# A change to a kernel

A Trainium2 kernel in raw Bass. Each change is traced through the code before it is run; then its result is given, and at the end why.

## The inputs

From the reference program:

~~~python
kernel_name = 'mk_seq_preln_d2_jaxref_r8_19a43b'
~~~

The reference program's inputs, by name, type and shape:

~~~text
L0_attn_x: float32 [1, 2048, 128]
L0_attn_Wq: float32 [128, 128]
L0_attn_Wk: float32 [128, 128]
L0_attn_Wv: float32 [128, 128]
L0_attn_Wproj: float32 [128, 128]
L0_attn_alpha_raw: float32 [16]
L0_attn_beta_raw: float32 [16]
L0_ffn_gate_w: float32 [8, 128]
L0_ffn_w1: float32 [8, 128, 256]
L0_ffn_w2: float32 [8, 256, 128]
L0_ffn_w3: float32 [8, 128, 256]
L1_attn_Wq: float32 [128, 1024]
L1_attn_bq: float32 [1024]
L1_attn_Wk: float32 [128, 64]
L1_attn_bk: float32 [64]
L1_attn_Wv: float32 [128, 64]
L1_attn_bv: float32 [64]
L1_attn_Wo: float32 [1024, 128]
L1_attn_bo: float32 [128]
L1_ffn_W1: float32 [128, 512]
L1_ffn_b1: float32 [512]
L1_ffn_W2: float32 [512, 128]
L1_ffn_b2: float32 [128]
~~~

## The kernel

This version passes the check below. Parts that the changes do not touch are left out, as marked.

~~~python
from contextlib import ExitStack
import concourse.bass as bass
from concourse import mybir
ALU = mybir.AluOpType
ACT = mybir.ActivationFunctionType
AX = mybir.AxisListType
F32 = mybir.dt.float32
F16 = mybir.dt.float16
P = 128
T = 2048
NT = T // P
NB = 4
BT = T // NB
TPB = NT // NB
HEADS = 16
DH = P // HEADS
SUB = NT
NSUB = T // SUB
RG = 4
NRG = NSUB // RG
SLOTS = 4
EXPERTS, HID, TOPK = 8, 256, 2
DK = 64
FF = 512
KT = T // P
QPIECE = 8
STEPS = KT // 2
MSPLIT = 64.0
EPS = 1e-5
MAX_CHUNKS = [2, 2, 3, 3, 3, 3, 0, 0]
FREE = {"y_ready": 2, "act1_ready": 2, "hid_ready": 2, "down_added": 3, "p_ready": 2, "pv_done": 4,
          "pool_acc": 7, "keysum_ready": 1, "mx_free": 2, "o_saved": 1, "wo_ready": 1, "wo_added": 1,
          "ff_ready": 4, "fo_added": 2, "m_psum": 16}
class Steps:
    def __init__(self, engine, sem):
        self.engine, self.sem, self.count = engine, sem, 0
    def __call__(self, instruction):
        instruction.then_inc(self.sem, 1)
        self.count = self.count + 1
        self.engine.wait_ge(self.sem, self.count)
def build(nc, io, out):
    with ExitStack() as ctx:
        def sb(name, shape, dt=F32, scope=ctx):
            return scope.enter_context(nc.sbuf_tensor(name, shape, dt))
        def sem(name):
            return ctx.enter_context(nc.semaphore(name))
        x = sb("x", [P, NT, P])
        xn = sb("xn", [P, NT, P])
        xnT = sb("xnT", [P, T])
# ... lines 50 to 54 left out
        ident = sb("ident", [P, P])
# ... lines 56 to 58 left out
        negmask = sb("negmask", [P, RG, P])
        eye4 = sb("eye4", [P, RG, P])
        ones = sb("ones", [P, 1])
        zeros16 = sb("zeros16", [DK, BT], F16)
        minus_half = sb("minus_half", [P, NT])
        earlier = sb("earlier", [P, EXPERTS, EXPERTS])
        wqkv = sb("wqkv", [P, 3 * P])
# ... lines 66 to 68 left out
        wq = sb("wq", [P, HEADS * DK])
        bq = sb("bq", [DK, HEADS])
# ... lines 71 to 90 left out
        sub = sa_("sub", [P, SLOTS, RG, 3 * P])
# ... lines 92 to 97 left out
        kprod = [kv[:, :, :],
                 sub[:, :, :, :].rearrange("p b g c -> p (b g c)")[:, 0:NT * 2 * P].rearrange("p (i c) -> p i c", i=NT)]
# ... lines 100 to 113 left out
        khh = sb("khh", [P, T], F16)
        klm = sb("klm", [DK + 2, T], F16)
        vt = sb("vt", [P, KT, DK])
        qhl = sb("qhl", [P, HEADS, BT], F16)
        qhm = sb("qhm", [DK + 2, HEADS, BT], F16)
        pr = sb("pr", [P, 4, 2, BT])
        acc = sb("acc", [P, 2, BT])
# ... lines 121 to 127 left out
        ps = ctx.enter_context(nc.psum_tensor("ps", [P, 8, BT], F32))
        def bank(b):
            return ps[:, b, :]
        MX, OB, SM = 4, 6, 7
        small16 = ps[:, SM, :].bitcast(F16)
        scratch = nc.dram_tensor("scratch", [T, 3 * P], F32, kind="Internal").ap()
        (x_in, w_in, consts, pool_step, dve_step, xn_ready, xnT_psum, xnT_ready, var_ready, rstd_ready,
         ab_exp, qkv_psum, qkv_ready, kss_ready, krn_ready, kn_ready, solved, scratch_out, qk_ready, qdots_ready,
         qprod_ready, qprod_used, kprod_ready, kk_summed, sub_zeroed, qo_psum, qo_sbuf, a_psum, a_masked, a_ready, m_psum, m_ready, y_psum, y_ready, proj_psum, x_added,
         gate_psum, shift_ready, gate_exp, up_psum, gt_psum, act1_ready, hid_ready, down_psum, down_added,
         kp_psum, kh_ready, kl_ready, vp_psum, v_ready, bo_added, q_psum, qh_ready, ql_ready, qm_copied,
         st_ready, p_ready, pv_done, pool_acc, keysum_ready, mx_ready, mx_free,
         max_step, rowmax_ready, tr_ready, t2_ready, o_saved, den_ready, den_read, wo_ready, wo_added,
         b2_added, ff_psum, ff_ready, fo_psum, fo_added, y_out, klm_ones) = (sem(n) for n in """
            x_in w_in consts pool_step dve_step xn_ready xnT_psum xnT_ready var_ready rstd_ready ab_exp
            qkv_psum qkv_ready kss_ready krn_ready kn_ready solved scratch_out qk_ready qdots_ready qprod_ready qprod_used kprod_ready kk_summed sub_zeroed qo_psum qo_sbuf a_psum
            a_masked a_ready m_psum m_ready y_psum y_ready proj_psum x_added gate_psum shift_ready gate_exp
            up_psum gt_psum act1_ready hid_ready down_psum down_added kp_psum kh_ready kl_ready vp_psum v_ready
            bo_added q_psum qh_ready ql_ready qm_copied st_ready p_ready pv_done pool_acc
            keysum_ready mx_ready mx_free max_step rowmax_ready tr_ready t2_ready o_saved den_ready den_read
            wo_ready wo_added b2_added ff_psum ff_ready fo_psum fo_added y_out klm_ones""".split())
        sub_in = [sem(f"sub_in{b}") for b in range(SLOTS)]
# ... lines 150 to 165 left out
        UP = 2 * NB
        NCH = TPB * NB
        ADDS = STEPS - 1
        def pieces(i):
            n = 1 + sum(-(-j // QPIECE) for j in range(1, i))
            return [(n + k, s, min(s + QPIECE, i)) for k, s in enumerate(range(0, i, QPIECE))]
        @block.sync
        def _(sp):
            sp.dma_start(x[:, :, :], xv).then_inc(x_in, 16)
            scr = scratch.rearrange("(p i) c -> p i c", p=P)
            for b in range(NB):
                rows = slice(TPB * b, TPB * (b + 1))
                sp.wait_ge(solved, TPB * (b + 1))
                sp.dma_start(scr[:, rows, :], ukk[:, rows, :, :].rearrange("p i a c -> p i (a c)")
                             ).then_inc(scratch_out, 16)
            sp.wait_ge(scratch_out, 16 * NB)
            sp.wait_ge(sub_zeroed, 1)
            groups = scratch.rearrange("(q g i) c -> q i g c", g=RG, i=SUB)
            with sp.Fori(0, NRG // SLOTS) as it:
# ... lines 185 to 190 left out
            def load_expert(e, s):
                loaded = ew_in[s]
                sp.dma_start(ew1[:, s, :], io["ew1"][bass.ds(e, 1)].rearrange("o d h -> (o d) h")).then_inc(loaded, 16)
                sp.dma_start(ew3[:, s, :], io["ew3"][bass.ds(e, 1)].rearrange("o d h -> (o d) h")).then_inc(loaded, 16)
                sp.dma_start(ew2[:, s, :, :],
                             io["ew2"][bass.ds(e, 1)].rearrange("o (j p) c -> (o p) j c", p=P)).then_inc(loaded, 16)
# ... lines 197 to 207 left out
        def _(pool):
            pool.sem_inc(pool_acc, FREE["pool_acc"])
# ... lines 210 to 223 left out
            for g in range(RG):
                nc.gpsimd.tensor_scalar(negmask[:, g, :], mask[:, :], -1.0, None, ALU.mult)
            nc.gpsimd.memset(ones[:, :], 1.0)
            nc.gpsimd.memset(zeros16[:, :], 0.0)
            nc.gpsimd.memset(yT[:, 0, :], 0.0)
            nc.gpsimd.memset(minus_half[:, :], -0.5)
            step(nc.gpsimd.memset(earlier[:, :, :], 1.0))
# ... lines 231 to 233 left out
            def rsqrt_rows(k):
                pool.wait_ge(var_ready, k)
                nc.gpsimd.tensor_tensor(rstd[:, :], var[:, :], minus_half[:, :],
                                        ALU.pow).then_inc(rstd_ready, 1)
            pool.wait_ge(consts, 1)
            rsqrt_rows(1)
            def query_keys(i):
                if i > 2:
                    pool.wait_ge(qdots_ready, i - 2)
                nc.gpsimd.tensor_tensor(qk[i % 2][:, 0:i, :], kaq[:, i, 1, :].unsqueeze(1).broadcast_to([P, i, P]),
                                        ukk[:, 0:i, 2, :], ALU.mult).then_inc(qk_ready, 1)
            def weigh_updates(i):
                pool.wait_ge(qdots_ready, i)
                pool.wait_ge(solved, i)
                for n, s0, s1 in pieces(i):
                    if n > 2:
                        pool.wait_ge(qprod_used, n - 2)
                    for a in range(2):
                        last = nc.gpsimd.tensor_tensor(
                            qprod[:, n % 2, 0:s1 - s0, a, :].rearrange("p s (h d) -> p s h d", d=DH),
                            ukk[:, s0:s1, a, :].rearrange("p s (h d) -> p s h d", d=DH),
                            qdots[:, i % 2, s0 * HEADS:s1 * HEADS].rearrange("p (s h) -> p s h", h=HEADS).unsqueeze(3)
                            .broadcast_to([P, s1 - s0, HEADS, DH]), ALU.mult)
                    last.then_inc(qprod_ready, 1)
            pool.wait_ge(kn_ready, 1)
            query_keys(1)
            for i in range(1, SUB):
                if i < SUB - 1:
                    query_keys(i + 1)
                weigh_updates(i)
            pool.wait_ge(solved, SUB)
            nc.gpsimd.memset(sub[:, :, :, :], 0.0).then_inc(sub_zeroed, 1)
            with pool.Fori(0, NRG // SLOTS) as it:
                for b in range(SLOTS):
                    pool.wait_ge(a_masked, (it * SLOTS + b) * 2 + 2)
                    nc.gpsimd.tensor_tensor(amat[:, b, :, :], amat[:, b, :, :], eye4[:, :, :],
                                            ALU.add).then_inc(a_ready, 1)
            rsqrt_rows(2)
            rsqrt_rows(3)
            pool.wait_ge(rstd_ready, 3)
            nc.gpsimd.memset(klm[DK:DK + 2, :], 1.0).then_inc(klm_ones, 1)
            pool.wait_ge(klm_ones, 1)
            nc.gpsimd.memset(klm[DK:DK + 1, :], MSPLIT).then_inc(klm_ones, 1)
            pool.wait_ge(klm_ones, 2)
            pool.wait_ge(xn_ready, 3 * NB)
            nc.gpsimd.tensor_tensor(x[:, :, :], x[:, :, :], bo[:, :].unsqueeze(1).broadcast_to([P, NT, P]),
                                    ALU.add).then_inc(bo_added, 1)
            with pool.Fori(0, NB) as qb:
                for h in range(HEADS):
                    pool.wait_ge(qh_ready, qb * HEADS + h + 1)
                    nc.gpsimd.tensor_tensor(qhm[0:DK, h, :], qhl[0:DK, h, :], zeros16[:, :],
                                            ALU.add).then_inc(qm_copied, 1)
                with pool.Fori(0, HEADS) as h:
                    u = qb * HEADS + h
                    for j in range(1, ADDS + 1):
                        pool.wait_ge(p_ready, u * STEPS + j + 1 + FREE["p_ready"])
                        if j == 1:
                            pool.wait_ge(keysum_ready, u + FREE["keysum_ready"])
                            first = pr[:, 0, :, :]
                        else:
                            pool.wait_ge(pool_acc, u * ADDS + j - 1 + FREE["pool_acc"])
                            first = acc[:, :, :]
                        nc.gpsimd.tensor_tensor(acc[:, :, :], first, pr[:, j % 4, :, :],
                                                ALU.add).then_inc(pool_acc, 1)
            rsqrt_rows(4)
            pool.wait_ge(xn_ready, 4 * NB)
            nc.gpsimd.tensor_tensor(x[:, :, :], x[:, :, :], b2[:, :].unsqueeze(1).broadcast_to([P, NT, P]),
                                    ALU.add).then_inc(b2_added, 1)
        @block.scalar
        def _(act):
            act.sem_inc(act1_ready, FREE["act1_ready"])
            act.sem_inc(p_ready, FREE["p_ready"])
# ... lines 306 to 311 left out
            def copy_xnT(k, b):
                act.wait_ge(xnT_psum, NB * (k - 1) + b + 1)
                nc.scalar.activation(xnT[:, BT * b:BT * (b + 1)], bank(b), ACT.Copy).then_inc(xnT_ready, 1)
# ... lines 315 to 322 left out
            for i in range(SUB):
                act.wait_ge(qo_psum, i + 1)
                if i > 0:
                    act.wait_ge(qprod_used, pieces(i)[-1][0])
                    nc.scalar.activation(yT[:, i, :], ps[:, 2 * (i % 2), 0:P], ACT.Copy)
                nc.scalar.activation(qT[:, i, :], ps[:, 2 * (i % 2) + 1, 0:P], ACT.Copy).then_inc(qo_sbuf, 1)
            for b in range(NB):
                copy_xnT(2, b)
            act.wait_ge(shift_ready, 1)
            nc.scalar.activation(probs[:, :, :], probs[:, :, :], ACT.Exp).then_inc(gate_exp, 1)
            with act.Fori(0, EXPERTS) as e:
                for n in range(UP):
                    act.wait_ge(up_psum, e * UP + n + 1)
                    act.wait_ge(hid_ready, e * UP + n - 1 + FREE["hid_ready"])
                    nc.scalar.activation(act1[:, n % 2, :], bank(2 * (n % 2)), ACT.Silu).then_inc(act1_ready, 1)
            for b in range(NB):
                copy_xnT(3, b)
            for b in range(NB):
                act.wait_ge(kp_psum, b + 1)
                nc.scalar.activation(khh[:, BT * b:BT * (b + 1)], bank(b), ACT.Identity,
                                     bias=bk2[:, 0:1]).then_inc(kh_ready, 1)
            def save_output(u):
                act.wait_ge(pv_done, (u + 1) * STEPS + FREE["pv_done"])
                act.wait_ge(wo_ready, u + FREE["wo_ready"])
                nc.scalar.activation(osb[:, :], bank(OB), ACT.Copy).then_inc(o_saved, 1)
            def exps(u, prev, nxt):
                for j in range(STEPS):
                    act.wait_ge(st_ready, u * STEPS + j + 1)
                    act.wait_ge(pv_done, u * STEPS + j - 3 + FREE["pv_done"])
                    if j < 4:
                        act.wait_ge(pool_acc, u * ADDS - 3 + j + FREE["pool_acc"])
                    else:
                        act.wait_ge(pool_acc, u * ADDS + max(1, j - 4) + FREE["pool_acc"])
                    nc.scalar.activation(pr[:, j % 4, :, :], ps[:, 2 * (j % 2):2 * (j % 2) + 2, :],
                                         ACT.Exp).then_inc(p_ready, 1)
                    if j == 0 and prev:
                        save_output(u - 1)
                if not nxt:
                    save_output(u)
            with act.Fori(0, NB) as qb:
                for k in range(HEADS // 2):
                    act.wait_ge(q_psum, qb * (HEADS // 2) + k + 1)
                    for half in range(2):
                        rows = slice(DK * half, DK * (half + 1))
                        h = 2 * k + half
                        nc.scalar.activation(qhl[0:DK, h, :], ps[rows, k % 4, :], ACT.Identity,
                                             bias=bq[:, h:h + 1]).then_inc(qh_ready, 1)
                exps(qb * HEADS, False, True)
                with act.Fori(1, HEADS - 1) as h:
                    exps(qb * HEADS + h, True, True)
                exps(qb * HEADS + HEADS - 1, True, False)
            for b in range(NB):
                copy_xnT(4, b)
            with act.Fori(0, NB // 2) as it:
                for s in range(2):
                    for j in range(FF // P):
                        act.wait_ge(ff_psum, (it * 2 + s) * (FF // P) + j + 1)
                        nc.scalar.activation(ffT[:, s, j, :], bank(j), ACT.Relu,
                                             bias=b1[:, j:j + 1]).then_inc(ff_ready, 1)
        @block.vector
        def _(dve):
            V = nc.vector
# ... lines 385 to 388 left out
            dve.sem_inc(mx_free, FREE["mx_free"])
# ... lines 390 to 392 left out
            def layernorm(k):
                step(V.tensor_reduce(row_sum[:, :], x[:, :, :], AX.X, ALU.add))
                step(V.tensor_scalar(mean[:, :], row_sum[:, :], 1.0 / P, None, ALU.mult))
                step(V.tensor_tensor(xn[:, :, :], x[:, :, :], mean[:, :].unsqueeze(2).broadcast_to([P, NT, P]),
                                     ALU.subtract))
                step(V.tensor_tensor(work[:, :, :], xn[:, :, :], xn[:, :, :], ALU.mult))
                step(V.tensor_reduce(row_sum[:, :], work[:, :, :], AX.X, ALU.add))
                V.tensor_scalar(var[:, :], row_sum[:, :], 1.0 / P, EPS, ALU.mult, ALU.add).then_inc(var_ready, 1)
                dve.wait_ge(rstd_ready, k)
                for b in range(NB):
                    t = slice(TPB * b, TPB * (b + 1))
                    V.tensor_tensor(xn[:, t, :], xn[:, t, :], rstd[:, t].unsqueeze(2).broadcast_to([P, TPB, P]),
                                    ALU.mult).then_inc(xn_ready, 1)
# ... lines 406 to 433 left out
            step(V.tensor_tensor(heads(kaq[:, :, 0, :]), heads(kn), per_head(ab[:, 0, :]), ALU.mult))
            V.tensor_copy(ukk[:, :, 1, :], kaq[:, :, 0, :]).then_inc(solved, 1)
            dve.wait_ge(solved, 1)
            def key_dots(i):
                row = kaq[:, i, 0, :].unsqueeze(1).broadcast_to([P, i, P])
                step(V.tensor_tensor(prod1[:, 0:i, :], row, ukk[:, 0:i, 2, :], ALU.mult))
                step(V.tensor_reduce(dots[:, 0:i * HEADS], prod1[:, 0:i, :].rearrange("p s (h d) -> p (s h) d", d=DH),
                                     AX.X, ALU.add))
            def products(i, s0, s1):
                for a in range(2):
                    last = V.tensor_tensor(heads(kprod[i % 2][:, s0:s1, a * P:(a + 1) * P]),
                                           heads(ukk[:, s0:s1, a, :]),
                                           dots[:, s0 * HEADS:s1 * HEADS].rearrange("p (s h) -> p s h", h=HEADS)
                                           .unsqueeze(3).broadcast_to([P, s1 - s0, HEADS, DH]), ALU.mult)
                last.then_inc(kprod_ready, 1)
            key_dots(1)
            for i in range(1, SUB):
# ... lines 451 to 454 left out
                V.tensor_reduce(qdots[:, i % 2, 0:i * HEADS],
                                qk[i % 2][:, 0:i, :].rearrange("p s (h d) -> p (s h) d", d=DH), AX.X,
                                ALU.add).then_inc(qdots_ready, 1)
                if i < SUB - 1:
                    dve.wait_ge(kprod_ready, 2 * i - 1)
                    key_dots(i + 1)
                    products(i + 1, 0, i)
                dve.wait_ge(kk_summed, i)
                own = ukk[:, i, 0:2, :].rearrange("p a c -> p (a c)")
                V.tensor_tensor(own, own, ps[:, 4 + i % 2, 0:2 * P], ALU.subtract).then_inc(solved, 1)
                dve.wait_ge(solved, i + 1)
            V.memset(mst[:, 0, :], 0.0).then_inc(m_ready, 1)
            def mask_transitions(c, b, half):
                dve.wait_ge(a_psum, c + 1)
                two = slice(2 * half, 2 * half + 2)
                V.tensor_tensor(amat[:, b, two, :], ps[:, b % 2, :].rearrange("p (g c) -> p g c", g=RG)[:, two, :],
                                negmask[:, 0:2, :], ALU.mult).then_inc(a_masked, 1)
            def add_outputs(c, b):
                dve.wait_ge(y_psum, c + 1)
                cols = yT[:, :, bass.ds(c * RG, RG)].rearrange("p i g -> p g i")
                V.tensor_tensor(cols, ps[:, 4 + b % 2, 0:RG * SUB].rearrange("p (g i) -> p g i", g=RG), cols,
                                ALU.add).then_inc(y_ready, 1)
            def states(c, b, first, last):
                for g in range(RG):
                    dve.wait_ge(m_psum, c * RG + g + 1 + FREE["m_psum"])
                    V.tensor_tensor(mst[:, (g + 1) % RG, :], ps[:, 2 + b % 2, g * P:(g + 1) * P], mask[:, :],
                                    ALU.mult).then_inc(m_ready, 1)
                    if g == 0 and not first:
                        add_outputs(c - 1, (b - 1) % SLOTS)
                    if g >= 2 and not last:
                        mask_transitions(c + 2, (b + 2) % SLOTS, g - 2)
# ... lines 486 to 523 left out
            def add_expert(e, b):
                n = e * NB + b
                dve.wait_ge(down_psum, n + 1)
                dve.wait_ge(down_added, n + FREE["down_added"])
                for t in range(TPB):
                    i = TPB * b + t
                    last = V.scalar_tensor_tensor(x[:, i, :], ps[:, 4 + b % 2, t * P:(t + 1) * P],
                                                  gatew[:, i, bass.ds(e, 1)], x[:, i, :], ALU.mult, ALU.add)
                last.then_inc(down_added, 1)
# ... lines 533 to 552 left out
            def chunk_max(u, m):
                dve.wait_ge(mx_ready, u * NCH + m + 1)
                V.tensor_reduce(cmax[:, m // NB, m % NB:m % NB + 1], bank(MX + m % 2), AX.X,
                                ALU.max).then_inc(mx_free, 1)
            def split_max(u):
                dve.wait_ge(mx_free, (u + 1) * NCH + FREE["mx_free"])
                V.tensor_reduce(nmax[:, :], cmax[:, :, :], AX.X, ALU.max, negate=True).then_inc(max_step, 1)
                dve.wait_ge(max_step, u * 2 + 1)
                V.tensor_scalar(m16[:, :, 0], nmax[:, :], 1.0 / MSPLIT, None, ALU.mult).then_inc(max_step, 1)
                dve.wait_ge(max_step, u * 2 + 2)
                V.scalar_tensor_tensor(m16[:, :, 1], m16[:, :, 0], -MSPLIT, nmax[:, :], ALU.mult,
                                       ALU.add).then_inc(rowmax_ready, 1)
            def place_max(u, h):
                dve.wait_ge(tr_ready, u + 1)
                V.tensor_copy(qhm[DK:DK + 2, bass.ds(h, 1), :].rearrange("p o c -> p (o c)"),
                              small16[DK:DK + 2, 0:BT]).then_inc(t2_ready, 1)
            def finish_sum(u):
                dve.wait_ge(pool_acc, (u + 1) * ADDS + FREE["pool_acc"])
                V.tensor_tensor(keysum[:, :], acc[:, 0, :], acc[:, 1, :], ALU.add).then_inc(keysum_ready, 1)
            def read_denominator(u):
                dve.wait_ge(den_ready, u + 1)
                V.reciprocal(rden[:, :], ps[:, SM, 0:TPB]).then_inc(den_read, 1)
            def add_head(u, qb):
                dve.wait_ge(wo_ready, u + 1 + FREE["wo_ready"])
                dve.wait_ge(wo_added, u + FREE["wo_added"])
                dve.wait_ge(den_read, u + 1)
                for t in range(TPB):
                    row = x[:, bass.ds(qb * TPB + t, 1), :].rearrange("p o c -> p (o c)")
                    last = V.scalar_tensor_tensor(row, ps[:, SM, t * P:(t + 1) * P], rden[:, t:t + 1], row, ALU.mult,
                                                  ALU.add)
                last.then_inc(wo_added, 1)
            def head(u, qb, h, prev, nxt):
                m = 0
                for j in range(STEPS):
                    if nxt:
                        for _ in range(MAX_CHUNKS[j]):
                            chunk_max(u + 1, m)
                            m += 1
                    if j == 1 and prev:
                        finish_sum(u - 1)
                    if j == 3 and prev:
                        read_denominator(u - 1)
                    if j == 4 and prev:
                        add_head(u - 1, qb)
                    if j == 6 and nxt:
                        split_max(u + 1)
                    if j == 7 and nxt:
                        place_max(u + 1, h + 1)
                if not nxt:
                    finish_sum(u)
                    read_denominator(u)
                    add_head(u, qb)
            dve.wait_ge(bo_added, 1)
            with dve.Fori(0, NB) as qb:
                for k in range(HEADS // 2):
                    dve.wait_ge(qh_ready, qb * HEADS + 2 * k + 2)
                    for half in range(2):
                        rows = slice(DK * half, DK * (half + 1))
                        h = 2 * k + half
                        V.scalar_tensor_tensor(qhl[DK:2 * DK, h, :], ps[rows, k % 4, :], bq[:, h:h + 1],
                                               qhl[0:DK, h, :], ALU.add, ALU.subtract).then_inc(ql_ready, 1)
                u0 = qb * HEADS
                for m in range(NCH):
                    chunk_max(u0, m)
                split_max(u0)
                place_max(u0, 0)
                head(u0, qb, 0, False, True)
                with dve.Fori(1, HEADS - 1) as h:
                    head(u0 + h, qb, h, True, True)
                head(u0 + HEADS - 1, qb, HEADS - 1, True, False)
            dve.wait_ge(wo_added, NB * HEADS + FREE["wo_added"])
            layernorm(4)
            dve.wait_ge(b2_added, 1)
            with dve.Fori(0, NB // 2) as it:
                for s in range(2):
                    dve.wait_ge(fo_psum, it * 2 + s + 1)
                    t = bass.ds((it * 2 + s) * TPB, TPB)
                    V.tensor_tensor(x[:, t, :], ps[:, 4 + s, :].rearrange("p (t c) -> p t c", t=TPB), x[:, t, :],
                                    ALU.add).then_inc(fo_added, 1)
        @block.tensor
        def _(pe):
            mm = nc.tensor.matmul
            pe.sem_inc(m_psum, FREE["m_psum"])
            pe.sem_inc(pv_done, FREE["pv_done"])
            pe.sem_inc(wo_ready, FREE["wo_ready"])
            def transpose_xn(k, b):
                pe.wait_ge(xn_ready, NB * (k - 1) + b + 1)
                for t in range(TPB):
                    last = nc.tensor.transpose(ps[:, b, t * P:(t + 1) * P], xn[:, TPB * b + t, :], ident[:, :])
                last.then_inc(xnT_psum, 1)
            def tile(i):
                return xnT[:, i * P:(i + 1) * P]
# ... lines 645 to 648 left out
            for b in range(NB):
                pe.wait_ge(xnT_ready, b + 1)
                for i in range(TPB * b, TPB * (b + 1)):
                    if i >= 4:
                        pe.wait_ge(qkv_ready, i - 3)
                    mm(ps[:, 4 + i % 4, 0:3 * P], tile(i), wqkv[:, :], start=True, stop=True).then_inc(qkv_psum, 1)
            def sum_products(i):
                if i > 2:
                    pe.wait_ge(solved, i - 1)
                for s in range(i):
                    if s == 0 and i > 1:
                        pe.wait_ge(kprod_ready, 2 * i - 2)
                    if s == i - 1:
                        pe.wait_ge(kprod_ready, 2 * i - 1)
                    last = mm(ps[:, 4 + i % 2, 0:2 * P], ident[:, :], kprod[i % 2][:, s, :], start=(s == 0),
                              stop=(s == i - 1))
                last.then_inc(kk_summed, 1)
            def sum_updates(i):
                o_bank, q_bank = ps[:, 2 * (i % 2), 0:P], ps[:, 2 * (i % 2) + 1, 0:P]
                if i < 2:
                    pe.wait_ge(xnT_ready, NB)
                else:
                    pe.wait_ge(qo_sbuf, i - 1)
                mm(q_bank, kaq[:, i, 1, :], ident[:, :], start=True, stop=(i == 0)).then_inc(qo_psum, 1)
                for n, s0, s1 in pieces(i):
                    pe.wait_ge(qprod_ready, n)
                    for s in range(s0, s1):
                        mm(o_bank, qprod[:, n % 2, s - s0, 0, :], ident[:, :], start=(s == 0), stop=(s == i - 1))
                        last = mm(q_bank, qprod[:, n % 2, s - s0, 1, :], neg_ident[:, :], start=False,
                                  stop=(s == i - 1))
                    last.then_inc(qprod_used, 1)
# ... lines 680 to 685 left out
            def operand(b, g, k):
                return sub[:, b, g, k * P:(k + 1) * P]
            def transitions(c, b, gs):
                for g in gs:
                    last = mm(ps[:, b % 2, g * P:(g + 1) * P], operand(b, g, 1), operand(b, g, 2), start=True,
                              stop=True)
                if gs[-1] == RG - 1:
                    last.then_inc(a_psum, 1)
            def additions(b, gs):
                for g in gs:
                    mm(ps[:, 2 + b % 2, g * P:(g + 1) * P], operand(b, g, 2), operand(b, g, 0), start=(g == 0),
                       stop=False, skip_group_check=True)
# ... lines 698 to 735 left out
            def expert_down(e, b, s):
                n = e * NB + b
                pe.wait_ge(hid_ready, n * 2 + 2 + FREE["hid_ready"])
                pe.wait_ge(down_added, n - 1 + FREE["down_added"])
                for t in range(TPB):
                    for j in range(HID // P):
                        last = mm(ps[:, 4 + b % 2, t * P:(t + 1) * P], hidT[:, b % 2, j, t * P:(t + 1) * P],
                                  ew2[:, s, j, :], start=(j == 0), stop=(j == HID // P - 1))
                last.then_inc(down_psum, 1)
# ... lines 745 to 761 left out
            for b in range(NB):
                pe.wait_ge(xnT_ready, 2 * NB + b + 1)
                mm(bank(b), wk2[:, :, :].rearrange("p a d -> p (a d)"), xnT[:, BT * b:BT * (b + 1)], start=True,
                   stop=True).then_inc(kp_psum, 1)
            for n in range(2):
                for t in range(8):
                    last = mm(ps[:, 4 + n, t * DK:(t + 1) * DK], tile(8 * n + t), wv[:, :], start=True, stop=True)
                last.then_inc(vp_psum, 1)
            pe.wait_ge(kl_ready, NB)
            pe.wait_ge(v_ready, 2)
            pe.wait_ge(klm_ones, 2)
            def scores(u, h, j, a):
                keys = slice((2 * j + a) * P, (2 * j + a + 1) * P)
                dst = bank(2 * (j % 2) + a)
                pe.wait_ge(p_ready, u * STEPS + j - 1 + FREE["p_ready"])
                mm(dst, khh[:, keys], qhl[:, bass.ds(h, 1), :].rearrange("p o c -> p (o c)"), start=True, stop=False)
                last = mm(dst, klm[:, keys], qhm[:, bass.ds(h, 1), :].rearrange("p o c -> p (o c)"), start=False,
                          stop=True)
                if a == 1:
                    last.then_inc(st_ready, 1)
            def max_scores(u, h, m):
                pe.wait_ge(mx_free, u * NCH + m - 1 + FREE["mx_free"])
                qt, kb = m // NB, m % NB
                mm(bank(MX + m % 2), qhl[:, bass.ds(h, 1), qt * P:(qt + 1) * P].rearrange("p o c -> p (o c)"),
                   khh[:, kb * BT:(kb + 1) * BT], start=True, stop=True).then_inc(mx_ready, 1)
            def turn_max(u):
                pe.wait_ge(rowmax_ready, u + 1)
                pe.wait_ge(wo_added, u - 1 + FREE["wo_added"])
                for qt in range(TPB):
                    last = nc.tensor.transpose(small16[DK:DK + 2, qt * P:(qt + 1) * P], m16[:, qt, :], ident16[:, :])
                last.then_inc(tr_ready, 1)
            def weigh_values(u, j):
                pe.wait_ge(p_ready, u * STEPS + j + 1 + FREE["p_ready"])
                if j == 0:
                    pe.wait_ge(o_saved, u + FREE["o_saved"])
                for a in range(2):
                    last = mm(ps[DK * a:DK * (a + 1), OB, :], vt[:, 2 * j + a, :], pr[:, j % 4, a, :], start=(j == 0),
                              stop=(j == STEPS - 1))
                last.then_inc(pv_done, 1)
            def denominator(u):
                pe.wait_ge(keysum_ready, u + 1 + FREE["keysum_ready"])
                for t in range(TPB):
                    last = mm(ps[:, SM, t:t + 1], keysum[:, t * P:(t + 1) * P], ones[:, :], start=True, stop=True)
                last.then_inc(den_ready, 1)
            def project_head(u, h):
                pe.wait_ge(den_read, u + 1)
                pe.wait_ge(o_saved, u + 1 + FREE["o_saved"])
                for t in range(TPB):
                    last = mm(ps[:, SM, t * P:(t + 1) * P], osb[:, t * P:(t + 1) * P],
                              wo2[:, bass.ds(h, 1), :].rearrange("p o c -> p (o c)"), start=True, stop=True)
                last.then_inc(wo_ready, 1)
            def head(u, h, prev, nxt):
                m = 0
                for j in range(STEPS):
                    if j == 0:
                        pe.wait_ge(t2_ready, u + 1)
                    chunks = list(range(m, m + MAX_CHUNKS[j])) if nxt else []
                    m += len(chunks)
                    scores(u, h, j, 0)
                    if chunks:
                        max_scores(u + 1, h + 1, chunks[0])
                    scores(u, h, j, 1)
                    if j == 7 and nxt:
                        turn_max(u + 1)
                    if chunks:
                        max_scores(u + 1, h + 1, chunks[1])
                    if j > 0:
                        weigh_values(u, j - 1)
                    elif prev:
                        weigh_values(u - 1, STEPS - 1)
                    if len(chunks) > 2:
                        max_scores(u + 1, h + 1, chunks[2])
                    if j == 2 and prev:
                        denominator(u - 1)
                    if j == 4 and prev:
                        project_head(u - 1, h - 1)
                if not nxt:
                    weigh_values(u, STEPS - 1)
                    denominator(u)
                    project_head(u, h)
            with pe.Fori(0, NB) as qb:
                u0 = qb * HEADS
                for k in range(HEADS // 2):
                    if k < 4:
                        pe.wait_ge(p_ready, u0 * STEPS + FREE["p_ready"])
                    else:
                        pe.wait_ge(ql_ready, qb * HEADS + 2 * (k - 3))
                    mm(bank(k % 4), wq[:, k * P:(k + 1) * P], xnT[:, bass.ds(qb * BT, BT)], start=True,
                       stop=True).then_inc(q_psum, 1)
                pe.wait_ge(ql_ready, qb * HEADS + HEADS)
                pe.wait_ge(qm_copied, qb * HEADS + HEADS)
                for m in range(NCH):
                    max_scores(u0, 0, m)
                turn_max(u0)
                head(u0, 0, False, True)
                with pe.Fori(1, HEADS - 1) as h:
                    head(u0 + h, h, True, True)
                head(u0 + HEADS - 1, HEADS - 1, True, False)
            for b in range(NB):
                transpose_xn(4, b)
            NF = FF // P
# ... lines 863 to 877 left out
def kernel(**inputs):
# ... lines 879 to 896 left out
    io = {name: nc.dram_tensor("in_" + name, a.shape, mybir.dt.from_np(a.dtype), kind="ExternalInput").ap()
          for name, a in arrays.items()}
    shape = arrays["x"].shape
    out = nc.dram_tensor("out", shape, F32, kind="ExternalOutput").ap()
# ... lines 901 to 904 left out
~~~

## The check

Each version is built for the chip and then run in the instruction-level simulator with its race detector on. The run must end, and the outputs must be finite and agree with the reference within bounds. A version can fail by a data race, a semaphore race, a deadlock, NaN or inf, wrong values, a read of memory that it has not written, or a refusal by the build. The simulator fills memory that was never written with NaN and refuses most reads of bytes that still belong to an earlier tile.

## Change 1, to the kernel above

~~~diff
--- before.py
+++ after.py
@@ -27,7 +27,7 @@
 STEPS = KT // 2
 MSPLIT = 64.0
 EPS = 1e-5
-MAX_CHUNKS = [2, 2, 3, 3, 3, 3, 0, 0]
+MAX_CHUNKS = [3, 2, 3, 3, 3, 2, 0, 0]
 FREE = {"y_ready": 2, "act1_ready": 2, "hid_ready": 2, "down_added": 3, "p_ready": 2, "pv_done": 4,
           "pool_acc": 7, "keysum_ready": 1, "mx_free": 2, "o_saved": 1, "wo_ready": 1, "wo_added": 1,
           "ff_ready": 4, "fo_added": 2, "m_psum": 16}
@@ -59,7 +59,6 @@
         negmask = sb("negmask", [P, RG, P])
         eye4 = sb("eye4", [P, RG, P])
         ones = sb("ones", [P, 1])
-        zeros16 = sb("zeros16", [DK, BT], F16)
         minus_half = sb("minus_half", [P, NT])
         earlier = sb("earlier", [P, EXPERTS, EXPERTS])
         wqkv = sb("wqkv", [P, 3 * P])
@@ -114,6 +113,8 @@
         khh = sb("khh", [P, T], F16)
         klm = sb("klm", [DK + 2, T], F16)
         vt = sb("vt", [P, KT, DK])
+        wqp = sb("wqp", [P, 2 * DK])
+        bqp = sb("bqp", [DK, 2])
         qhl = sb("qhl", [P, HEADS, BT], F16)
         qhm = sb("qhm", [DK + 2, HEADS, BT], F16)
         pr = sb("pr", [P, 4, 2, BT])
@@ -135,7 +136,7 @@
          ab_exp, qkv_psum, qkv_ready, kss_ready, krn_ready, kn_ready, solved, scratch_out, qk_ready, qdots_ready,
          qprod_ready, qprod_used, kprod_ready, kk_summed, sub_zeroed, qo_psum, qo_sbuf, a_psum, a_masked, a_ready, m_psum, m_ready, y_psum, y_ready, proj_psum, x_added,
          gate_psum, shift_ready, gate_exp, up_psum, gt_psum, act1_ready, hid_ready, down_psum, down_added,
-         kp_psum, kh_ready, kl_ready, vp_psum, v_ready, bo_added, q_psum, qh_ready, ql_ready, qm_copied,
+         kp_psum, kh_ready, kl_ready, vp_psum, v_ready, bo_added, wq_ready, q_psum, qh_ready, ql_ready, qm_copied,
          st_ready, p_ready, pv_done, pool_acc, keysum_ready, mx_ready, mx_free,
          max_step, rowmax_ready, tr_ready, t2_ready, o_saved, den_ready, den_read, wo_ready, wo_added,
          b2_added, ff_psum, ff_ready, fo_psum, fo_added, y_out, klm_ones) = (sem(n) for n in """
@@ -143,7 +144,7 @@
             qkv_psum qkv_ready kss_ready krn_ready kn_ready solved scratch_out qk_ready qdots_ready qprod_ready qprod_used kprod_ready kk_summed sub_zeroed qo_psum qo_sbuf a_psum
             a_masked a_ready m_psum m_ready y_psum y_ready proj_psum x_added gate_psum shift_ready gate_exp
             up_psum gt_psum act1_ready hid_ready down_psum down_added kp_psum kh_ready kl_ready vp_psum v_ready
-            bo_added q_psum qh_ready ql_ready qm_copied st_ready p_ready pv_done pool_acc
+            bo_added wq_ready q_psum qh_ready ql_ready qm_copied st_ready p_ready pv_done pool_acc
             keysum_ready mx_ready mx_free max_step rowmax_ready tr_ready t2_ready o_saved den_ready den_read
             wo_ready wo_added b2_added ff_psum ff_ready fo_psum fo_added y_out klm_ones""".split())
         sub_in = [sem(f"sub_in{b}") for b in range(SLOTS)]
@@ -166,6 +167,18 @@
         UP = 2 * NB
         NCH = TPB * NB
         ADDS = STEPS - 1
+        def attention(engine, pair):
+            last_k = HEADS // 2 - 1
+            def rest(qb):
+                with engine.Fori(1, last_k) as k:
+                    pair(qb, k, qb, k + 1, False, False)
+            pair(0, 0, 0, 1, True, False)
+            with engine.Fori(0, NB - 1) as qb:
+                rest(qb)
+                pair(qb, last_k, qb + 1, 0, False, False)
+                pair(qb + 1, 0, qb + 1, 1, False, False)
+            rest(NB - 1)
+            pair(NB - 1, last_k, None, None, False, True)
         def pieces(i):
             n = 1 + sum(-(-j // QPIECE) for j in range(1, i))
             return [(n + k, s, min(s + QPIECE, i)) for k, s in enumerate(range(0, i, QPIECE))]
@@ -224,7 +237,6 @@
             for g in range(RG):
                 nc.gpsimd.tensor_scalar(negmask[:, g, :], mask[:, :], -1.0, None, ALU.mult)
             nc.gpsimd.memset(ones[:, :], 1.0)
-            nc.gpsimd.memset(zeros16[:, :], 0.0)
             nc.gpsimd.memset(yT[:, 0, :], 0.0)
             nc.gpsimd.memset(minus_half[:, :], -0.5)
             step(nc.gpsimd.memset(earlier[:, :, :], 1.0))
@@ -261,8 +273,6 @@
                 if i < SUB - 1:
                     query_keys(i + 1)
                 weigh_updates(i)
-            pool.wait_ge(solved, SUB)
-            nc.gpsimd.memset(sub[:, :, :, :], 0.0).then_inc(sub_zeroed, 1)
             with pool.Fori(0, NRG // SLOTS) as it:
                 for b in range(SLOTS):
                     pool.wait_ge(a_masked, (it * SLOTS + b) * 2 + 2)
@@ -279,10 +289,6 @@
             nc.gpsimd.tensor_tensor(x[:, :, :], x[:, :, :], bo[:, :].unsqueeze(1).broadcast_to([P, NT, P]),
                                     ALU.add).then_inc(bo_added, 1)
             with pool.Fori(0, NB) as qb:
-                for h in range(HEADS):
-                    pool.wait_ge(qh_ready, qb * HEADS + h + 1)
-                    nc.gpsimd.tensor_tensor(qhm[0:DK, h, :], qhl[0:DK, h, :], zeros16[:, :],
-                                            ALU.add).then_inc(qm_copied, 1)
                 with pool.Fori(0, HEADS) as h:
                     u = qb * HEADS + h
                     for j in range(1, ADDS + 1):
@@ -345,7 +351,18 @@
                 act.wait_ge(pv_done, (u + 1) * STEPS + FREE["pv_done"])
                 act.wait_ge(wo_ready, u + FREE["wo_ready"])
                 nc.scalar.activation(osb[:, :], bank(OB), ACT.Copy).then_inc(o_saved, 1)
-            def exps(u, prev, nxt):
+            def save_queries(n, k):
+                act.wait_ge(q_psum, n + 1)
+                for half in range(2):
+                    head = qhl[0:DK, bass.ds(2 * k + half, 1), :].rearrange("p o c -> p (o c)")
+                    nc.scalar.activation(head, ps[DK * half:DK * (half + 1), MX, :], ACT.Identity,
+                                         bias=bqp[:, half:half + 1]).then_inc(qh_ready, 1)
+            def copy_queries(n, k, half):
+                act.wait_ge(qh_ready, 2 * n + half + 1)
+                src = qhl[0:DK, bass.ds(2 * k + half, 1), :].rearrange("p o c -> p (o c)")
+                dst = qhm[0:DK, bass.ds(2 * k + half, 1), :].rearrange("p o c -> p (o c)")
+                nc.scalar.activation(dst, src, ACT.Copy).then_inc(qm_copied, 1)
+            def exps(u, prev, n, next_k):
                 for j in range(STEPS):
                     act.wait_ge(st_ready, u * STEPS + j + 1)
                     act.wait_ge(pv_done, u * STEPS + j - 3 + FREE["pv_done"])
@@ -357,20 +374,20 @@
                                          ACT.Exp).then_inc(p_ready, 1)
                     if j == 0 and prev:
                         save_output(u - 1)
-                if not nxt:
-                    save_output(u)
-            with act.Fori(0, NB) as qb:
-                for k in range(HEADS // 2):
-                    act.wait_ge(q_psum, qb * (HEADS // 2) + k + 1)
-                    for half in range(2):
-                        rows = slice(DK * half, DK * (half + 1))
-                        h = 2 * k + half
-                        nc.scalar.activation(qhl[0:DK, h, :], ps[rows, k % 4, :], ACT.Identity,
-                                             bias=bq[:, h:h + 1]).then_inc(qh_ready, 1)
-                exps(qb * HEADS, False, True)
-                with act.Fori(1, HEADS - 1) as h:
-                    exps(qb * HEADS + h, True, True)
-                exps(qb * HEADS + HEADS - 1, True, False)
+                    if next_k is not None:
+                        if j == 5:
+                            save_queries(n + 1, next_k)
+                        if j >= 6:
+                            copy_queries(n + 1, next_k, j - 6)
+            def pair(qb, k, next_qb, next_k, first, last):
+                n = qb * (HEADS // 2) + k
+                exps(2 * n, not first, n, next_k)
+                exps(2 * n + 1, True, n, None)
+            save_queries(0, 0)
+            copy_queries(0, 0, 0)
+            copy_queries(0, 0, 1)
+            attention(act, pair)
+            save_output(NB * HEADS - 1)
             for b in range(NB):
                 copy_xnT(4, b)
             with act.Fori(0, NB // 2) as it:
@@ -441,7 +458,7 @@
                                      AX.X, ALU.add))
             def products(i, s0, s1):
                 for a in range(2):
-                    last = V.tensor_tensor(heads(kprod[i % 2][:, s0:s1, a * P:(a + 1) * P]),
+                    last = V.tensor_tensor(heads(kprod[1 - i % 2][:, s0:s1, a * P:(a + 1) * P]),
                                            heads(ukk[:, s0:s1, a, :]),
                                            dots[:, s0 * HEADS:s1 * HEADS].rearrange("p (s h) -> p s h", h=HEADS)
                                            .unsqueeze(3).broadcast_to([P, s1 - s0, HEADS, DH]), ALU.mult)
@@ -459,6 +476,9 @@
                     dve.wait_ge(kprod_ready, 2 * i - 1)
                     key_dots(i + 1)
                     products(i + 1, 0, i)
+                if i == SUB - 1:
+                    dve.wait_ge(kk_summed, i - 1)
+                    V.memset(sub[:, :, :, :], 0.0).then_inc(sub_zeroed, 1)
                 dve.wait_ge(kk_summed, i)
                 own = ukk[:, i, 0:2, :].rearrange("p a c -> p (a c)")
                 V.tensor_tensor(own, own, ps[:, 4 + i % 2, 0:2 * P], ALU.subtract).then_inc(solved, 1)
@@ -581,45 +601,54 @@
                     last = V.scalar_tensor_tensor(row, ps[:, SM, t * P:(t + 1) * P], rden[:, t:t + 1], row, ALU.mult,
                                                   ALU.add)
                 last.then_inc(wo_added, 1)
-            def head(u, qb, h, prev, nxt):
+            def pick_weights(k):
+                V.tensor_copy(bqp[:, :], bq[:, bass.ds(2 * k, 2)])
+                V.tensor_copy(wqp[:, :], wq[:, bass.ds(2 * k * DK, 2 * DK)]).then_inc(wq_ready, 1)
+            def low_queries(n, k):
+                dve.wait_ge(qh_ready, 2 * n + 2)
+                for half in range(2):
+                    dst = qhl[DK:2 * DK, bass.ds(2 * k + half, 1), :].rearrange("p o c -> p (o c)")
+                    high = qhl[0:DK, bass.ds(2 * k + half, 1), :].rearrange("p o c -> p (o c)")
+                    V.scalar_tensor_tensor(dst, ps[DK * half:DK * (half + 1), MX, :], bqp[:, half:half + 1], high,
+                                           ALU.add, ALU.subtract).then_inc(ql_ready, 1)
+            def head(u, n, prev, next_head, next_k):
                 m = 0
                 for j in range(STEPS):
-                    if nxt:
+                    if next_head is not None:
                         for _ in range(MAX_CHUNKS[j]):
                             chunk_max(u + 1, m)
                             m += 1
-                    if j == 1 and prev:
+                    if j == 0 and next_k is not None:
+                        dve.wait_ge(ql_ready, 2 * n + 2)
+                        pick_weights(next_k)
+                    if j == 1 and prev is not None:
                         finish_sum(u - 1)
-                    if j == 3 and prev:
+                    if j == 3 and prev is not None:
                         read_denominator(u - 1)
-                    if j == 4 and prev:
-                        add_head(u - 1, qb)
-                    if j == 6 and nxt:
+                    if j == 4 and prev is not None:
+                        add_head(u - 1, prev)
+                    if j == 6 and next_head is not None:
                         split_max(u + 1)
-                    if j == 7 and nxt:
-                        place_max(u + 1, h + 1)
-                if not nxt:
-                    finish_sum(u)
-                    read_denominator(u)
-                    add_head(u, qb)
+                    if j == 6 and next_k is not None:
+                        low_queries(n + 1, next_k)
+                    if j == 7 and next_head is not None:
+                        place_max(u + 1, next_head)
+            def pair(qb, k, next_qb, next_k, first, last):
+                n = qb * (HEADS // 2) + k
+                before = None if first else (qb - 1 if isinstance(k, int) and k == 0 else qb)
+                head(2 * n, n, before, 2 * k + 1, next_k)
+                head(2 * n + 1, n, qb, None if last else 2 * next_k, None)
             dve.wait_ge(bo_added, 1)
-            with dve.Fori(0, NB) as qb:
-                for k in range(HEADS // 2):
-                    dve.wait_ge(qh_ready, qb * HEADS + 2 * k + 2)
-                    for half in range(2):
-                        rows = slice(DK * half, DK * (half + 1))
-                        h = 2 * k + half
-                        V.scalar_tensor_tensor(qhl[DK:2 * DK, h, :], ps[rows, k % 4, :], bq[:, h:h + 1],
-                                               qhl[0:DK, h, :], ALU.add, ALU.subtract).then_inc(ql_ready, 1)
-                u0 = qb * HEADS
-                for m in range(NCH):
-                    chunk_max(u0, m)
-                split_max(u0)
-                place_max(u0, 0)
-                head(u0, qb, 0, False, True)
-                with dve.Fori(1, HEADS - 1) as h:
-                    head(u0 + h, qb, h, True, True)
-                head(u0 + HEADS - 1, qb, HEADS - 1, True, False)
+            pick_weights(0)
+            low_queries(0, 0)
+            for m in range(NCH):
+                chunk_max(0, m)
+            split_max(0)
+            place_max(0, 0)
+            attention(dve, pair)
+            finish_sum(NB * HEADS - 1)
+            read_denominator(NB * HEADS - 1)
+            add_head(NB * HEADS - 1, NB - 1)
             dve.wait_ge(wo_added, NB * HEADS + FREE["wo_added"])
             layernorm(4)
             dve.wait_ge(b2_added, 1)
@@ -660,7 +689,7 @@
                         pe.wait_ge(kprod_ready, 2 * i - 2)
                     if s == i - 1:
                         pe.wait_ge(kprod_ready, 2 * i - 1)
-                    last = mm(ps[:, 4 + i % 2, 0:2 * P], ident[:, :], kprod[i % 2][:, s, :], start=(s == 0),
+                    last = mm(ps[:, 4 + i % 2, 0:2 * P], ident[:, :], kprod[1 - i % 2][:, s, :], start=(s == 0),
                               stop=(s == i - 1))
                 last.then_inc(kk_summed, 1)
             def sum_updates(i):
@@ -779,7 +808,9 @@
                           stop=True)
                 if a == 1:
                     last.then_inc(st_ready, 1)
-            def max_scores(u, h, m):
+            def max_scores(u, h, m, pairs_ready):
+                if m == 0:
+                    pe.wait_ge(ql_ready, pairs_ready)
                 pe.wait_ge(mx_free, u * NCH + m - 1 + FREE["mx_free"])
                 qt, kb = m // NB, m % NB
                 mm(bank(MX + m % 2), qhl[:, bass.ds(h, 1), qt * P:(qt + 1) * P].rearrange("p o c -> p (o c)"),
@@ -810,53 +841,55 @@
                     last = mm(ps[:, SM, t * P:(t + 1) * P], osb[:, t * P:(t + 1) * P],
                               wo2[:, bass.ds(h, 1), :].rearrange("p o c -> p (o c)"), start=True, stop=True)
                 last.then_inc(wo_ready, 1)
-            def head(u, h, prev, nxt):
+            def make_queries(n, qb):
+                pe.wait_ge(wq_ready, n + 1)
+                pe.wait_ge(mx_free, (2 * n - 1) * NCH - 1 + FREE["mx_free"])
+                mm(bank(MX), wqp[:, :], xnT[:, bass.ds(qb * BT, BT)], start=True, stop=True).then_inc(q_psum, 1)
+            def head(u, h, prev, next_head, n, next_qb):
                 m = 0
+                nxt = next_head is not None
+                ready = 2 * n + 2 if next_qb is not None or not nxt else 2 * n + 4
                 for j in range(STEPS):
                     if j == 0:
                         pe.wait_ge(t2_ready, u + 1)
+                        pe.wait_ge(qm_copied, u + 1)
                     chunks = list(range(m, m + MAX_CHUNKS[j])) if nxt else []
                     m += len(chunks)
                     scores(u, h, j, 0)
                     if chunks:
-                        max_scores(u + 1, h + 1, chunks[0])
+                        max_scores(u + 1, next_head, chunks[0], ready)
                     scores(u, h, j, 1)
                     if j == 7 and nxt:
                         turn_max(u + 1)
                     if chunks:
-                        max_scores(u + 1, h + 1, chunks[1])
+                        max_scores(u + 1, next_head, chunks[1], ready)
                     if j > 0:
                         weigh_values(u, j - 1)
-                    elif prev:
+                    elif prev is not None:
                         weigh_values(u - 1, STEPS - 1)
                     if len(chunks) > 2:
-                        max_scores(u + 1, h + 1, chunks[2])
-                    if j == 2 and prev:
+                        max_scores(u + 1, next_head, chunks[2], ready)
+                    if j == 2 and prev is not None:
                         denominator(u - 1)
-                    if j == 4 and prev:
-                        project_head(u - 1, h - 1)
-                if not nxt:
-                    weigh_values(u, STEPS - 1)
-                    denominator(u)
-                    project_head(u, h)
-            with pe.Fori(0, NB) as qb:
-                u0 = qb * HEADS
-                for k in range(HEADS // 2):
-                    if k < 4:
-                        pe.wait_ge(p_ready, u0 * STEPS + FREE["p_ready"])
-                    else:
-                        pe.wait_ge(ql_ready, qb * HEADS + 2 * (k - 3))
-                    mm(bank(k % 4), wq[:, k * P:(k + 1) * P], xnT[:, bass.ds(qb * BT, BT)], start=True,
-                       stop=True).then_inc(q_psum, 1)
-                pe.wait_ge(ql_ready, qb * HEADS + HEADS)
-                pe.wait_ge(qm_copied, qb * HEADS + HEADS)
-                for m in range(NCH):
-                    max_scores(u0, 0, m)
-                turn_max(u0)
-                head(u0, 0, False, True)
-                with pe.Fori(1, HEADS - 1) as h:
-                    head(u0 + h, h, True, True)
-                head(u0 + HEADS - 1, HEADS - 1, True, False)
+                    if j == 4 and prev is not None:
+                        project_head(u - 1, prev)
+                    if j == 5 and next_qb is not None:
+                        make_queries(n + 1, next_qb)
+            def pair(qb, k, next_qb, next_k, first, last):
+                n = qb * (HEADS // 2) + k
+                before = None if first else (HEADS - 1 if isinstance(k, int) and k == 0 else 2 * k - 1)
+                head(2 * n, 2 * k, before, 2 * k + 1, n, next_qb)
+                head(2 * n + 1, 2 * k + 1, 2 * k, None if last else 2 * next_k, n, None)
+            pe.wait_ge(wq_ready, 1)
+            pe.wait_ge(v_ready, 2)
+            mm(bank(MX), wqp[:, :], xnT[:, 0:BT], start=True, stop=True).then_inc(q_psum, 1)
+            for m in range(NCH):
+                max_scores(0, 0, m, 2)
+            turn_max(0)
+            attention(pe, pair)
+            weigh_values(NB * HEADS - 1, STEPS - 1)
+            denominator(NB * HEADS - 1)
+            project_head(NB * HEADS - 1, HEADS - 1)
             for b in range(NB):
                 transpose_xn(4, b)
             NF = FF // P
~~~

### Trace

1. Hunks in order.
- `MAX_CHUNKS` becomes [3,2,3,3,3,2,0,0]; the sum stays 16.
- `zeros16` goes (1024 B); `wqp` [128,128] F32 and `bqp` [64,2] arrive (520 B).
- Semaphore `wq_ready` is added to both name lists at the same position.
- `attention(engine, pair)` walks pairs of heads: the first peeled, then `Fori` with peeled boundaries, then the last.
- Pool loses the `sub` memset with its `wait_ge(solved, SUB)`, and the `qhm` copies.
- ACT gains `save_queries` (PSUM bank 4, `bqp`, `qhl`) and `copy_queries` (`qhm`).
- DVE and PE swap `kprod[i % 2]` for `kprod[1 - i % 2]`; DVE zeroes `sub` at i=15.
- DVE gains `pick_weights` and `low_queries`; its head loop is re-indexed.
- PE gains a `ql_ready` wait at m==0, a `qm_copied` wait, and `make_queries` into bank MX=4.

2. `kprod` swap and the `sub` memset. Does DVE zero products that PE still reads? `kprod[1]` aliases `sub` and now serves even i; the last is i=14. At i=15 DVE runs `dve.wait_ge(kk_summed, i - 1)`, value 14, which the last matmul of `sum_products(14)` raises. Products for i=15 sit in `kv`. PE and DVE use the same index expression. SP still waits `sub_zeroed` 1 before loading. The removed Pool wait on `solved` 16 guarded only that memset among the printed lines. Other uses of `kv` and `sub` lie partly in left-out lines, and the verdict does not rest on them.

3. `wqp` and `bqp`: who writes, and when are they overwritten? `pick_weights(0)` writes both, and the second copy raises `wq_ready` to 1. PE waits 1, then its matmul raises `q_psum`; ACT waits `q_psum` 1 before reading `bqp`. The next `pick_weights` comes at j==0 of head(2n) after `dve.wait_ge(ql_ready, 2 * n + 2)`. That value follows DVE's own reads, which followed `qh_ready` 2n+2 (ACT's reads), which followed the matmul reading `wqp`. For n=0: 2; n=15: 32; n=30: 62. Closed by that wait. The operands are SBUF copies and a [64,1] scalar slice, with one PSUM input in `low_queries`, which is legal by the Trainium skill's PSUM page (at most one PSUM tensor input on VectorE).

4. `qhl` and `qhm` readiness. `copy_queries(n+1, ·)` raises `qm_copied` one per head; PE waits u+1 at j==0, so head 2n+2 needs 2n+3, supplied at j=6 of `exps(2n)`. Head 2n+3 needs 2n+4, supplied at j=7. Copies for pair 0 precede `attention`. For the copied rows of `qhm` this closes at `pe.wait_ge(qm_copied, u + 1)`.

5. Bank 4 is now shared between the even-numbered score chunks and the query matmul. Does `make_queries` wait until DVE has read the last chunk there?
`chunk_max(u, m)` raises `mx_free`, which starts at 2. After index u*16+m finishes, the value is u*16+m+3.
In pair 0, head(0) issues `max_scores(1, ·, m)`. The chunk counts put m=14 and 15 at j=5. Chunk 14 goes to bank MX + 14 % 2 = 4, global index 30; its read is done at `mx_free` = 33.
At the end of j=5 comes `make_queries(1, next_qb)`, with `pe.wait_ge(mx_free, (2 * n - 1) * NCH - 1 + FREE["mx_free"])`. With n=1: 16 - 1 + 2 = 17. That covers 15 reads, indices 0 to 14, which is chunk 14 of head 0, not of head 1. The value is 16 short.

6. Does something else order it? The nearest PE wait is `max_scores` for m=15: 16 + 15 - 1 + 2 = 32, so 30 reads, indices 0 to 29. Index 30 is uncovered.
- `wq_ready` 2 comes from DVE's j==0, after 3 chunks.
- `weigh_values(0, 4)` waits `p_ready` for j=4. ACT's chain leads to `st_ready`, `pv_done` and `pool_acc`; Pool's chain reaches DVE only through `keysum_ready`, raised at DVE's j==1.
- In later pairs `project_head` waits `den_read`, raised at DVE's j==3 after 3+2+3+3=11 chunks.
None passes chunk 14's read. So PE's write of bank 4 and DVE's `V.tensor_reduce(... bank(MX + m % 2) ...)` for m=14 are unordered. By the Trainium skill's PSUM page, a TensorE write and a VectorE read of the same bank and quadrant must be kept apart by a semaphore. Middle trip, n'=16: wait 31*16+1=497, needed 513; the same gap of 16 recurs in every pair.

7. Other users of bank 4. ACT's `save_queries` reads it after `q_psum`; DVE's `low_queries` follows `qh_ready` 2n+2, so those two reads are ordered. The next score write there, m=0 of head 2n+2, waits `ql_ready` 2n+4, raised after both reads. The first `make_queries` equivalent waits `v_ready` 2 for banks 4 and 5. These hold; chunk 14 against the query matmul is open.

8. PE's `ready` value: `2 * n + 2 if next_qb is not None or not nxt else 2 * n + 4`. In an ordinary pair, head(2n) has next_qb set, so 2n+2; head(2n+1) has None, so 2n+4. In the last pair, `pair(NB - 1, last_k, None, None, False, True)` gives n=31. Head(62) has `next_head = 2k+1` = 15, so `nxt` is true, and next_qb is None. `ready` = 66. `ql_ready` rises twice per `low_queries`, which runs for n=0 to 31: total 64. `max_scores(63, 15, 0, 66)` waits for a value never reached. PE stops for ever in head 62, so the version would hang there if it got that far.

9. DVE boundaries: `before` is None on the first pair, qb-1 for a peeled k=0, otherwise qb; `add_head(u-1, prev)` follows. PE's `HEADS - 1` or `2 * k - 1` matches. ACT's `save_output` for u=511... the total is NB*HEADS = 64 heads, so the trailing call is u=63, consistent with the other engines.

10. Weighing. Two faults follow from printed lines. The unordered write of bank 4 occurs in pair 0 and is a missing order on every schedule, whether or not the two accesses overlap in time; in practice `weigh_values` delays the query matmul, so values may come out right, yet the detector goes by ordering. The hang is certain but lies in pair 31. The race is met about thirty pairs earlier, so it is forecast as the first failure, with the hang as the alternative if the detector does not report it.

Verdict before the run: it fails with a data race (chance of passing: 2 in 100).

### Result

The version failed with a data race.

~~~text
PsumBankConflict: PSUM bank conflict (core 0): PE WRITE(ps) and the earlier DVE READ(ps) both use PSUM bank 4, partitions 0-31, and nothing orders them: the earlier instruction is DVE instruction #646 and engine PE is only synchronized with DVE instructions through #645.
Prior Instruction I-2474 : DVE TensorReduce wait:S[mx_ready]>=31 out=[dt.float32@cmax_set+14:[[16, 128], [1, 1]]] in=[dt.float32@ps_set+2048:[[4096, 128], [1, 512]]] op=AluOpType.max axis=AxisListType.X  update:S[mx_free]++1
Current Instruction I-5095 :  PE Matmult wait:S[mx_free]>=17 out=[dt.float32@ps_set+2048:[[4096, 128], [1, 512]]] in=[dt.float32@xnT_set:[[2048, 128], [1, 512]], dt.float32@wqp_set:[[128, 128], [1, 128]]] start_tensor_calc=True stop_tensor_calc=True tile_size=(128, 128) tile_position=(0, 0)  update:S[q_psum]++1
~~~

## Trying a fix

Steps 5 and 6 found this race: PE's `S[mx_free]>=17` reaches head 0's chunk 14, while head 1's, the prior read waiting on `S[mx_ready]>=31`, needs 33. Step 8's unreachable `ql_ready` 66 in head 62 is mended too.

~~~diff
--- before.py
+++ after.py
@@ -844,10 +844,10 @@
             def make_queries(n, qb):
                 pe.wait_ge(wq_ready, n + 1)
-                pe.wait_ge(mx_free, (2 * n - 1) * NCH - 1 + FREE["mx_free"])
+                pe.wait_ge(mx_free, 2 * n * NCH - 1 + FREE["mx_free"])
                 mm(bank(MX), wqp[:, :], xnT[:, bass.ds(qb * BT, BT)], start=True, stop=True).then_inc(q_psum, 1)
             def head(u, h, prev, next_head, n, next_qb):
                 m = 0
                 nxt = next_head is not None
-                ready = 2 * n + 2 if next_qb is not None or not nxt else 2 * n + 4
+                ready = 2 * n + 2
                 for j in range(STEPS):
                     if j == 0:
@@ -880,5 +880,5 @@
                 before = None if first else (HEADS - 1 if isinstance(k, int) and k == 0 else 2 * k - 1)
                 head(2 * n, 2 * k, before, 2 * k + 1, n, next_qb)
-                head(2 * n + 1, 2 * k + 1, 2 * k, None if last else 2 * next_k, n, None)
+                head(2 * n + 1, 2 * k + 1, 2 * k, None if last else 2 * next_k, n + 1, None)
             pe.wait_ge(wq_ready, 1)
             pe.wait_ge(v_ready, 2)
~~~

The query matmul now waits 33 for pair 1 and 513 for pair 16, exactly past chunk 14's read in bank 4. DVE reaches that read at j=5, before `low_queries`, so no cycle arises. Head 62 waits `ql_ready` 64, which is supplied; odd heads still wait 2n+4, through the passed n + 1. The remaining risk is a later fault that the early stop hid, at a query-block boundary or in left-out lines. Chance of passing: 87 in 100.

The patched version passed the check.

The run confirms that the race is gone and that all 64 heads now finish; the patched version was not run on a chip. The new wait cures the fault and adds no more order than needed: it ends exactly at chunk 14's read and leaves chunk 15 of bank 5 free. Neither mend was tested alone, and nothing of the change is given up. No other place needs mending in the printed lines.

## Why change 1 failed

The deciding rule is in the message and on the Trainium skill's PSUM page: a TensorE write and a VectorE read of one bank and quadrant need a semaphore between them. Before the change the query matmuls wrote only banks 0 to 3, and bank 4 served score chunks, each with its own `mx_free` wait.

The second fault has its own rule: a wait for at least a count must not exceed the total that the semaphore ever reaches.

On a chip. It is exposed: an overlap raises `PSUM_COLLISION` and corrupts the read, and an early matmul replaces scores not yet reduced. How often they would overlap is not run.

The trace in hindsight. Steps 5 and 6 decided it, by comparing the written wait with the last read of the bank and then looking for any other chain. Recounted, their numbers hold, 497 against 513 for n'=16 included. The result settles that no other chain orders the read.

One number is false: step 9's "u=511" should be 63, and that step corrects it itself. Step 6's "every pair" is too wide: the last pair, n=31, issues no query matmul, because its `next_qb` is None.

Step 8's hang stands on the code and was never seen in a run, since the race stopped the version first. The patched version does not have it: head 62 now waits for 64, the final value of `ql_ready`. Step 2 left other users of `kv` and `sub` to unprinted lines, and the run that passed met no fault there.

To carry over. When a new matmul is given a PSUM bank that a double-buffered stream already uses, compute its semaphore wait from the global index of the last read of that bank before it in program order, and check that number against the wait written, for the first trip and the last. Where the read and the matmul share a quadrant of that bank, a lower number is enough only if something else, such as another chain of waits, already orders that read before the matmul.
